# A change to a kernel

A Trainium2 kernel in Tile. Each change is traced through the code before it is run; then its result is given, and at the end why.

## The inputs

From the reference program:

~~~python
kernel_name = 'mk_conv_preact_d4_conv_nchw32_28bf94'
~~~

The reference program's inputs, by name, type and shape:

~~~text
x: float32 [16, 32, 128, 128]
L0_conv_A_a: float32 [128, 128]
L0_conv_A_m: float32 [128, 128]
L0_conv_beta: float32 [3]
L0_conv_W_add: float32 [128, 128]
L0_conv_W_mod: float32 [128, 128]
L0_conv_W1: float32 [128, 256]
L0_conv_b1: float32 [128]
L0_conv_w2: float32 [128]
L0_conv_b2: float32 [1]
L1_conv_offset_conv_w: float32 [18, 32, 3, 3]
L1_conv_offset_conv_b: float32 [18]
L1_conv_gn_offset_w: float32 [18]
L1_conv_gn_offset_b: float32 [18]
L1_conv_in_proj_w: float32 [36, 9]
L1_conv_conv1d_w: float32 [18, 4]
L1_conv_conv1d_b: float32 [18]
L1_conv_x_proj_w: float32 [33, 18]
L1_conv_dt_proj_w: float32 [18, 1]
L1_conv_dt_proj_b: float32 [18]
L1_conv_A_log: float32 [18, 16]
L1_conv_A_b_log: float32 [18, 16]
L1_conv_D_ssm: float32 [18]
L1_conv_out_proj_w: float32 [9, 18]
L1_conv_altho: float32 []
L1_conv_dsc_w: float32 [32, 32, 9, 1]
L1_conv_dsc_b: float32 [32]
L1_conv_gn_w: float32 [32]
L1_conv_gn_b: float32 [32]
L2_conv_weight: float32 [32, 32, 3, 3]
L2_conv_bias: float32 [32]
L3_conv_conv1_w: float32 [32, 160, 3, 3]
L3_conv_conv1_b: float32 [32]
L3_conv_conv2_w: float32 [32, 32, 3, 3]
L3_conv_conv2_b: float32 [32]
L3_conv_conv3_w: float32 [32, 32, 3, 3]
L3_conv_conv3_b: float32 [32]
L3_conv_conv4_w: float32 [32, 32, 3, 3]
L3_conv_conv4_b: float32 [32]
L3_conv_conv5_w: float32 [32, 32, 3, 3]
L3_conv_conv5_b: float32 [32]
L3_conv_conv6_w: float32 [32, 32, 3, 3]
L3_conv_conv6_b: float32 [32]
L3_conv_conv7_w: float32 [32, 32, 3, 3]
L3_conv_conv7_b: float32 [32]
L3_conv_deconv1_w: float32 [32, 32, 2, 2]
L3_conv_deconv1_b: float32 [32]
L3_conv_deconv2_w: float32 [32, 32, 2, 2]
L3_conv_deconv2_b: float32 [32]
L3_conv_deconv3_w: float32 [32, 32, 2, 2]
L3_conv_deconv3_b: float32 [32]
~~~

## The kernel

This version passes the check below. Parts that the changes do not touch are left out, as marked.

~~~python
import math
from contextlib import ExitStack
import numpy as np
import concourse.bass as bass
import concourse.tile as tile
from concourse import mybir
from concourse._compat import with_exitstack
F32 = mybir.dt.float32
AF = mybir.ActivationFunctionType
ALU = mybir.AluOpType
AX = mybir.AxisListType
PSUM = bass.MemoryType.PSUM
DRAM = bass.MemoryType.DRAM
P = 128
B, T, HW = 16, 32, 128
L = HW * HW
NG = B // 4
EPS = 1e-5
K9 = 9
DI = 18
NS = 16
CH = 512
def load(nc, pool, ap, tag):
    t = pool.tile(list(ap.shape), F32, name=tag, tag=tag)
    nc.sync.dma_start(t, ap)
    return t
def rstd_of(nc, pool, var, n, m, tag):
    r = pool.tile([n, m], F32, name=tag, tag=tag)
    nc.vector.tensor_scalar_add(r, var, EPS)
    nc.scalar.activation(r, r, AF.Sqrt)
    nc.vector.reciprocal(r, r)
    return r
def group_stats(nc, pool, psum, mv, avg, n, tag):
    pm = psum.tile([n, 2], F32, name=tag + "_pm", tag="gst")
    nc.tensor.matmul(pm[:, 0:1], avg, mv[:, 0:1], start=True, stop=True)
    mean = pool.tile([n, 1], F32, name=tag + "_m", tag="gs_m")
    nc.vector.tensor_copy(mean, pm[:, 0:1])
    d = pool.tile([n, 1], F32, name=tag + "_d", tag="gs_d")
    nc.vector.tensor_sub(d, mv[:, 0:1], mean)
    nc.vector.tensor_mul(d, d, d)
    nc.vector.tensor_add(d, d, mv[:, 1:2])
    pv = psum.tile([n, 2], F32, name=tag + "_pv", tag="gst")
    nc.tensor.matmul(pv[:, 0:1], avg, d, start=True, stop=True)
    return mean, pv[:, 0:1]
def pair_norm(nc, pool, psum, stats, pairavg, scale, bias, n, tag):
    mv = pool.tile([n, 2], F32, name=tag + "_mv", tag="pn_mv")
    nc.vector.bn_aggr(mv, stats)
    mean, var = group_stats(nc, pool, psum, mv, pairavg, n, tag)
    r = rstd_of(nc, pool, var, n, 1, "pn_r")
    nc.vector.tensor_copy(scale, r)
    nc.vector.tensor_scalar(bias, mean, r, -1.0, ALU.mult, ALU.mult)
def layer0(tc, w, x, x1, nb=B):
    nc = tc.nc
    with ExitStack() as ctx:
        cp = ctx.enter_context(tc.tile_pool(name="l0c", bufs=1))
        xp = ctx.enter_context(tc.tile_pool(name="l0x", bufs=2))
        wp = ctx.enter_context(tc.tile_pool(name="l0w", bufs=2))
        rp = ctx.enter_context(tc.tile_pool(name="l0r", bufs=3))
        sp = ctx.enter_context(tc.tile_pool(name="l0s", bufs=2))
        ps_s = ctx.enter_context(tc.tile_pool(name="l0ps", bufs=2, space=PSUM))
        ps_1 = ctx.enter_context(tc.tile_pool(name="l0p1", bufs=1, space=PSUM))
        xs = {}
        def fetch(b):
            xt = xp.tile([P, T, HW], F32, name="x", tag="x")
            for q in range(4):
                nc.sync.dma_start(
                    xt[:, 8 * q : 8 * q + 8],
                    x[b, 8 * q : 8 * q + 8].rearrange("t c d -> c t d"),
                )
            xs[b] = xt
# ... lines 71 to 81 left out
        zw = cp.tile([P, 63], F32, name="zw", tag="zw")
        nc.vector.memset(zw, 0.0)
        nc.sync.dma_start(zw[:, 31:32], w["w2"])
        nw2 = cp.tile([P, HW], F32, name="nw2", tag="nw2")
        nc.vector.tensor_scalar_mul(nw2, zw[:, 31:32].to_broadcast([P, HW]), -1.0)
        avg = cp.tile([P, P], F32, name="avg", tag="avg")
# ... lines 88 to 90 left out
        bm = cp.tile([P, 1], F32, name="bm", tag="bm")
# ... lines 92 to 100 left out
        def normalise(b):
            xt = xs[b]
            h = xp.tile([P, T, HW], F32, name="h", tag="h")
            sm = sp.tile([P, 16], F32, name="sm", tag="sm")
# ... lines 105 to 109 left out
            pm = ps_1.tile([P, 16], F32, name="pm", tag="tr")
            nc.tensor.matmul(pm, avg, sm, start=True, stop=True)
            nm = sp.tile([P, 16], F32, name="nm", tag="nm")
            nc.scalar.mul(nm, pm, -1.0)
            sq = sp.tile([P, 16], F32, name="sq", tag="sq")
# ... lines 115 to 119 left out
            pv = ps_1.tile([P, 16], F32, name="pv", tag="tr")
# ... lines 121 to 130 left out
        for b in range(nb):
# ... lines 132 to 135 left out
            for tt in range(T // 4):
                t0 = 4 * tt
                ptr = ps_1.tile([P, 4, HW], F32, name="ptr", tag="tr")
                for k in range(4):
                    nc.tensor.transpose(ptr[:, k], h[:, t0 + k], ident)
                hT = wp.tile([P, 4, HW], F32, name="hT", tag="hT")
                nc.scalar.copy(hT, ptr)
                hs = wp.tile([P, 4, HW], F32, name="hs", tag="hs")
# ... lines 144 to 149 left out
                pu = ps_s.tile([P, 4, HW], F32, name="pu", tag="pp")
                nc.tensor.matmul(pu, wu, hs, start=True, stop=True)
                pv = ps_s.tile([P, 4, HW], F32, name="pv", tag="pp")
                nc.tensor.matmul(pv, wv, hs, start=True, stop=True)
                su = wp.tile([P, 4, HW], F32, name="su", tag="su")
                nv = wp.tile([P, 4, HW], F32, name="nv", tag="nv")
# ... lines 156 to 159 left out
                pS = ps_s.tile([P, 4, HW], F32, name="pS", tag="pS")
                for i in range(32):
                    R = rp.tile([P, 4, 4, HW], F32, name="R", tag="R")
# ... lines 163 to 168 left out
                    for q in range(4):
                        nc.tensor.matmul(
                            pS[32 * q : 32 * q + 32], zw[:, 31 - i : 63 - i], R[:, q],
                            start=(i == 0), stop=False,
                            tile_position=(0, 32 * q), skip_group_check=True,
                        )
                for k in range(4):
# ... lines 176 to 178 left out
                G = wp.tile([P, 4, HW], F32, name="G", tag="G")
                nc.scalar.activation(G, pS, AF.Sigmoid, bias=b2)
                nc.vector.tensor_mul(G, G, aa.unsqueeze(1).to_broadcast([P, 4, HW]))
                pa = ps_1.tile([P, 4, HW], F32, name="pa", tag="pam")
                pm = ps_1.tile([P, 4, HW], F32, name="pmm", tag="pz")
                for k in range(4):
                    nc.tensor.matmul(pm[:, k], h[:, t0 + k], am, start=True, stop=True)
                mT = wp.tile([P, 4, HW], F32, name="mT", tag="mT")
# ... lines 187 to 189 left out
                aT = wp.tile([P, 4, HW], F32, name="aT", tag="aT")
                nc.scalar.copy(aT, pa)
                pz = ps_1.tile([P, 4, HW], F32, name="pz", tag="pz")
# ... lines 193 to 195 left out
                o = wp.tile([P, 4, HW], F32, name="o", tag="o")
                nc.vector.scalar_tensor_tensor(
                    o, h[:, t0 : t0 + 4], bet[:, 0:1], xt[:, t0 : t0 + 4], ALU.mult, ALU.add
                )
                nc.vector.tensor_add(o, o, pz)
                r0 = (b % 4) * T + t0
                nc.gpsimd.dma_start(
                    x1[b // 4][r0 : r0 + 4].rearrange("t (c d) -> c t d", d=HW), o
                )
                if tt == 3 and b + 1 < nb:
                    normalise(b + 1)
def clear_border(nc, t, n, m):
    nc.gpsimd.memset(t[:, 0], 0.0)
    nc.gpsimd.memset(t[:, n - 1], 0.0)
    nc.gpsimd.memset(t[:, 1 : n - 1, 0:1], 0.0)
    nc.gpsimd.memset(t[:, 1 : n - 1, m - 1 : m], 0.0)
def load_norm_padded(nc, pool, sp, psum, xg, pairavg, scale, bias, tag):
    hp = pool.tile([P, HW + 2, HW + 2], F32, name=tag, tag=tag)
    clear_border(nc, hp, HW + 2, HW + 2)
    for q in range(8):
        nc.sync.dma_start(
            hp[:, 1 + 16 * q : 17 + 16 * q, 1 : HW + 1],
            xg[:, 2048 * q : 2048 * q + 2048].rearrange("p (r c) -> p r c", c=HW),
        )
    st = sp.tile([P, 32, 6], F32, name=tag + "_st", tag="st32")
    for i in range(32):
        nc.vector.bn_stats(st[:, i], hp[:, 1 + 4 * i : 5 + 4 * i, 1 : HW + 1])
    pair_norm(nc, sp, psum, st, pairavg, scale, bias, P, tag)
    for q in range(4):
        v = hp[:, 1 + 32 * q : 33 + 32 * q, 1 : HW + 1]
        nc.vector.tensor_scalar(v, v, scale, bias, ALU.mult, ALU.add)
    return hp
def conv9(nc, ps, wt, src, r0, nr, nw):
    for t in range(9):
        dy, dx = divmod(t, 3)
        nc.tensor.matmul(
            ps, wt[:, t], src[:, r0 + dy : r0 + dy + nr, dx : dx + nw],
            start=(t == 0), stop=(t == 8),
        )
def layer1_offsets(tc, w, x1, tok, sb1, groups=range(NG)):
    nc = tc.nc
    with ExitStack() as ctx:
        cp = ctx.enter_context(tc.tile_pool(name="ac", bufs=1))
        hpool = ctx.enter_context(tc.tile_pool(name="ah", bufs=2))
        op = ctx.enter_context(tc.tile_pool(name="ao", bufs=1))
        sp = ctx.enter_context(tc.tile_pool(name="as", bufs=2))
        psum = ctx.enter_context(tc.tile_pool(name="ap", bufs=4, space=PSUM))
        psg = ctx.enter_context(tc.tile_pool(name="apg", bufs=2, space=PSUM))
        pairavg = load(nc, cp, w["pairavg"], "pairavg")
        wt = load(nc, cp, w["off_w"], "off_w")
        cols = load(nc, cp, w["off_cols"], "off_cols")
        for g in groups:
            hp = load_norm_padded(
                nc, hpool, sp, psg, x1[g], pairavg, sb1[:, g, 0:1], sb1[:, g, 1:2], "hp"
            )
            off = op.tile([40, L], F32, name="off", tag="off")
            st = sp.tile([40, 32, 6], F32, name="ost", tag="ost")
            for i in range(32):
                ps = psum.tile([40, 512], F32, name="ps", tag="ps")
                conv9(nc, ps, wt, hp, 4 * i, 4, HW)
                nc.scalar.activation(
                    off[:, 512 * i : 512 * i + 512].rearrange("p (h c r) -> p h r c", h=2, r=2),
                    ps.rearrange("p (h r c) -> p h r c", h=2, r=2),
                    AF.Identity, bias=cols[:, 0:1],
                )
                nc.vector.bn_stats(st[:, i], off[:, 512 * i : 512 * i + 512])
            sc = sp.tile([40, 1], F32, name="osc", tag="osc")
            bi = sp.tile([40, 1], F32, name="obi", tag="obi")
            pair_norm(nc, sp, psg, st, pairavg[:40, :40], sc, bi, 40, "on")
            nc.vector.tensor_mul(sc, sc, cols[:, 1:2])
            nc.vector.tensor_scalar(bi, bi, cols[:, 1:2], cols[:, 2:3], ALU.mult, ALU.add)
            for q in range(4):
                v = off[:, 4096 * q : 4096 * q + 4096]
                nc.scalar.activation(v, v, AF.Tanh, bias=bi, scale=sc)
            for b in range(4):
                r = ((4 * g + b) % 8) * K9
                nc.gpsimd.dma_start(tok[(4 * g + b) // 8][r : r + K9], off[10 * b : 10 * b + K9])
def layer1_scan(tc, w, tok, ymap, halves=(0, 1)):
    nc = tc.nc
    NR = 8 * K9
    NCH = L // CH
    with ExitStack() as ctx:
        cp = ctx.enter_context(tc.tile_pool(name="bc", bufs=1))
        wconv = load(nc, cp, w["m_in"], "m_in")
        cw = load(nc, cp, w["m_conv"], "m_conv")
        wc = cp.tile([NR, 2, 4, NR], F32, name="wc", tag="wc")
        for dh in range(2):
            nc.vector.tensor_mul(
                wc[:, dh], cw[:, dh], wconv[:, dh].unsqueeze(1).to_broadcast([NR, 4, NR])
            )
        wdt = load(nc, cp, w["m_x0"], "m_x0")
# ... lines 287 to 289 left out
        wbc = load(nc, cp, w["m_bc"], "m_bc")
        cols = load(nc, cp, w["m_cols"], "m_cols")
        wo = load(nc, cp, w["m_out"], "m_out")
        red = load(nc, cp, w["red"], "red")
# ... lines 294 to 299 left out
        a2 = cp.tile([NR, 1], F32, name="a2", tag="a2")
        nc.scalar.activation(a2, al, AF.Abs)
        nc.scalar.activation(a2, a2, AF.Exp, scale=-1.0)
        nc.vector.tensor_scalar_add(a2, a2, 1.0)
        nc.scalar.activation(a2, a2, AF.Ln)
        nc.vector.scalar_tensor_tensor(a2, al, 0.0, a2, ALU.max, ALU.add)
        nc.vector.tensor_scalar_max(a2, a2, 0.01)
        nc.vector.tensor_scalar_mul(wo, wo, a2)
        yp = ctx.enter_context(tc.tile_pool(name="by", bufs=1))
        for hb in halves:
            yacc = yp.tile([NR, L], F32, name="yacc", tag="yacc")
            with ExitStack() as c2:
                hd = c2.enter_context(tc.tile_pool(name="bh", bufs=2))
                sp = c2.enter_context(tc.tile_pool(name="bs", bufs=3))
                sst = c2.enter_context(tc.tile_pool(name="bst", bufs=2))
                dp = c2.enter_context(tc.tile_pool(name="bd", bufs=3, space=DRAM))
                ps2 = c2.enter_context(tc.tile_pool(name="bp", bufs=3, space=PSUM))
                def head(dr, c):
                    l0 = c * CH
                    yt = hd.tile([NR, CH + 6], F32, name="yt", tag="yt")
# ... lines 320 to 327 left out
                    for dh in range(2):
                        ps = ps2.tile([NR, CH], F32, name="psu", tag="mm")
# ... lines 330 to 334 left out
                        t = hd.tile([NR, CH], F32, name=f"u{dh}", tag=f"u{dh}")
                        nc.scalar.activation(t, ps, AF.Silu, bias=cols[:, dh, 0:1])
                        u.append(t)
                    for dh in range(2):
                        ps = ps2.tile([NR, CH], F32, name="psz", tag="mm")
# ... lines 340 to 342 left out
                        t = hd.tile([NR, CH], F32, name=f"z{dh}", tag=f"z{dh}")
# ... lines 344 to 346 left out
                    for i in range(2):
                        ps = ps2.tile([P, CH], F32, name="psbc", tag="mm")
# ... lines 349 to 352 left out
                        t = hd.tile([P, CH], F32, name=f"bc{i}", tag=f"bc{i}")
                        nc.scalar.copy(t, ps)
                        bc.append(t)
                    for dh in range(2):
                        ps = ps2.tile([NR, CH], F32, name="psdt", tag="mm")
# ... lines 358 to 361 left out
                        e = hd.tile([NR, CH], F32, name="e", tag="e")
                        nc.scalar.activation(e, ps, AF.Abs, bias=cols[:, dh, 1:2])
                        nc.scalar.activation(e, e, AF.Exp, scale=-1.0)
                        r = hd.tile([NR, CH], F32, name="r", tag="r")
# ... lines 366 to 369 left out
                        t = hd.tile([NR, 2, CH], F32, name=f"dt{dh}", tag=f"dt{dh}")
# ... lines 371 to 375 left out
                        m = dp.tile([NR, 2, CH], F32, name=f"dm{dh}", tag=f"dm{dh}")
# ... lines 377 to 379 left out
                for dr in range(2):
                    order = list(range(NCH)) if dr == 0 else list(range(NCH - 1, -1, -1))
                    state = sst.tile([P, DI], F32, name="state", tag="state")
                    nc.vector.memset(state, 0.0)
                    nxt = head(dr, order[0])
                    for n, c in enumerate(order):
                        yt, u, zs, dt, bc = nxt
                        gs = []
                        for dh in range(2):
                            py = ps2.tile([NR, CH], F32, name="py", tag="py")
                            for d9 in range(9):
                                d = 9 * dh + d9
                                dd = sp.tile([P, 2, CH], F32, name="dd", tag="dd", bufs=4)
# ... lines 393 to 395 left out
                                dA = sp.tile([P, CH], F32, name="dA", tag="dA")
# ... lines 397 to 399 left out
                                dB = sp.tile([P, CH], F32, name="dB", tag="dB")
                                nc.vector.tensor_mul(dB, bc[0], dd[:, 1])
                                hh = sp.tile([P, CH], F32, name="hh", tag="hh")
# ... lines 403 to 414 left out
                                hc = sp.tile([P, CH], F32, name="hc", tag="hc")
# ... lines 416 to 421 left out
                            t = hd.tile([NR, CH], F32, name=f"g{dh}", tag=f"g{dh}")
# ... lines 423 to 427 left out
                        po = ps2.tile([NR, CH], F32, name="po", tag="mm")
# ... lines 429 to 440 left out
            with tc.tile_pool(name="byt", bufs=1) as tp:
                yo = tp.tile([NR, HW, HW], F32, name="yo", tag="yo")
# ... lines 443 to 450 left out
def layer1_sample(tc, w, x1, x2, ymap, sb1, batches=range(B)):
    nc = tc.nc
    XB = 8
    HC = 4
    with ExitStack() as ctx:
        cp = ctx.enter_context(tc.tile_pool(name="cc", bufs=1))
        hpool = ctx.enter_context(tc.tile_pool(name="ch", bufs=1))
        fp = ctx.enter_context(tc.tile_pool(name="cf", bufs=4))
        yp = ctx.enter_context(tc.tile_pool(name="cy", bufs=3))
        op = ctx.enter_context(tc.tile_pool(name="co", bufs=1))
        xp = ctx.enter_context(tc.tile_pool(name="cx", bufs=1))
        sp = ctx.enter_context(tc.tile_pool(name="cs", bufs=2))
        psf = ctx.enter_context(tc.tile_pool(name="cpf", bufs=2, space=PSUM))
        pso = ctx.enter_context(tc.tile_pool(name="cpo", bufs=2, space=PSUM))
        psg = ctx.enter_context(tc.tile_pool(name="cpg", bufs=2, space=PSUM))
        dw = load(nc, cp, w["dsc_w"], "dsc_w")
        rows = load(nc, cp, w["dsc_rows"], "dsc_rows")
        ident = load(nc, cp, w["ident"], "ident")
        nrow = load(nc, cp, w["nrow"], "nrow")
        avg = cp.tile([P, P], F32, name="avg", tag="avg")
        nc.vector.memset(avg, 1.0 / P)
        h1, hg = None, None
        for b in batches:
            g, j = divmod(b, 4)
            if g != hg:
                h1, hg = hpool.tile([P, HW, HW], F32, name="h1", tag="h1"), g
# ... lines 477 to 485 left out
            xt = xp.tile([P, T, HW], F32, name="xt", tag="xt")
# ... lines 487 to 489 left out
            ob = op.tile([P, T, HW], F32, name="ob", tag="ob")
            feats = {}
            def features(n):
                ft = fp.tile([P, XB, K9 * T], F32, name="ft", tag="ft")
                for i in range(XB):
                    ps = psf.tile([P, K9 * T], F32, name="psf", tag="psf")
                    nc.tensor.matmul(
                        ps, h1[32 * j : 32 * j + 32, :, n * XB + i], dw[32 * j : 32 * j + 32],
                        start=True, stop=True,
                    )
                    nc.vector.tensor_scalar_mul(ft[:, i], ps, -1.0)
                feats[n] = ft
            po = None
            for n in range(HW // HC):
# ... lines 504 to 507 left out
                yb = yp.tile([P, K9, HC * HW], F32, name="yb", tag="yb")
# ... lines 509 to 514 left out
                if n % 4 == 0:
                    po = pso.tile([P, 4, HW], F32, name="po", tag="po")
# ... lines 517 to 525 left out
                if n % 4 == 3:
                    oc = yp.tile([P, 4, HW], F32, name="oc", tag="oc")
                    nc.scalar.copy(oc, po)
                    pt = pso.tile([P, 4, HC, T], F32, name="pt", tag="pt")
                    for m in range(4):
                        nc.tensor.transpose(
                            pt[:, m].rearrange("p c o -> p (c o)"), oc[:, m], ident
                        )
                    s = slice(c0 + HC - 16, c0 + HC)
                    nc.vector.tensor_add(
                        ob[:, :, s].rearrange("p o (m c) -> p o m c", c=HC),
                        pt.rearrange("p m c o -> p o m c"),
                        rows[:, 0].unsqueeze(2).unsqueeze(3).to_broadcast([P, T, 4, HC]),
                    )
            st = sp.tile([P, 8, 6], F32, name="st", tag="st")
            mv = sp.tile([P, 8, 2], F32, name="mv", tag="mv")
            for og in range(8):
                nc.vector.bn_stats(st[:, og], ob[:, 4 * og : 4 * og + 4])
                nc.vector.bn_aggr(mv[:, og], st[:, og])
            pm = psg.tile([P, 8], F32, name="pm", tag="pg")
            nc.tensor.matmul(pm, avg, mv[:, :, 0], start=True, stop=True)
            mean = sp.tile([P, 8], F32, name="mean", tag="mean")
            nc.vector.tensor_copy(mean, pm)
            d = sp.tile([P, 8], F32, name="d", tag="d")
# ... lines 550 to 552 left out
            pv = psg.tile([P, 8], F32, name="pv", tag="pg")
            nc.tensor.matmul(pv, avg, d, start=True, stop=True)
            r = rstd_of(nc, sp, pv, P, 8, "r8")
            sc = sp.tile([P, 8, 4], F32, name="sc", tag="sc")
            nc.vector.tensor_mul(
                sc, rows[:, 1].rearrange("p (a b) -> p a b", b=4),
                r.unsqueeze(2).to_broadcast([P, 8, 4]),
            )
            bi = sp.tile([P, 8, 4], F32, name="bi", tag="bi")
            nc.vector.tensor_mul(bi, sc, mean.unsqueeze(2).to_broadcast([P, 8, 4]))
            nc.vector.tensor_sub(bi, rows[:, 2].rearrange("p (a b) -> p a b", b=4), bi)
            scf = sc.rearrange("p a b -> p (a b)").unsqueeze(2).to_broadcast([P, T, HW])
            bif = bi.rearrange("p a b -> p (a b)").unsqueeze(2).to_broadcast([P, T, HW])
            nc.vector.tensor_add(xt, xt, bif)
            nc.vector.tensor_mul(ob, ob, scf)
            nc.vector.tensor_add(ob, ob, xt)
            nc.gpsimd.dma_start(
                x2[g][T * j : T * j + T].rearrange("o (r c) -> r o c", c=HW), ob
            )
def layer2(tc, w, x2, x3, sb3, groups=range(NG)):
    nc = tc.nc
    with ExitStack() as ctx:
        cp = ctx.enter_context(tc.tile_pool(name="dc", bufs=1))
        hpool = ctx.enter_context(tc.tile_pool(name="dh", bufs=2))
        xp = ctx.enter_context(tc.tile_pool(name="dx", bufs=2))
        sp = ctx.enter_context(tc.tile_pool(name="dsp", bufs=2))
        psum = ctx.enter_context(tc.tile_pool(name="dp", bufs=4, space=PSUM))
        psg = ctx.enter_context(tc.tile_pool(name="dpg", bufs=2, space=PSUM))
        pairavg = load(nc, cp, w["pairavg"], "pairavg")
        wt = load(nc, cp, w["l2_w"], "l2_w")
        bcol = load(nc, cp, w["l2_b"], "l2_b")
        for g in groups:
            sc = sp.tile([P, 1], F32, name="sc", tag="sc")
            bi = sp.tile([P, 1], F32, name="bi", tag="bi")
            hp = load_norm_padded(nc, hpool, sp, psg, x2[g], pairavg, sc, bi, "hp")
            st = sp.tile([P, 32, 6], F32, name="st3", tag="st3")
            for q in range(8):
                xs = xp.tile([P, 2048], F32, name="xs", tag="xs")
                nc.sync.dma_start(xs, x2[g][:, 2048 * q : 2048 * q + 2048])
                xo = xp.tile([P, 2048], F32, name="xo", tag="xo")
                for i in range(4):
                    ps = psum.tile([P, 512], F32, name="ps", tag="ps")
                    conv9(nc, ps, wt, hp, 16 * q + 4 * i, 4, HW)
                    v = slice(512 * i, 512 * i + 512)
                    nc.vector.scalar_tensor_tensor(
                        xo[:, v], ps, bcol, xs[:, v], ALU.add, ALU.add
                    )
                    nc.vector.bn_stats(st[:, 4 * q + i], xo[:, v])
                nc.scalar.dma_start(x3[g][:, 2048 * q : 2048 * q + 2048], xo)
            pair_norm(nc, sp, psg, st, pairavg, sb3[:, g, 0:1], sb3[:, g, 1:2], P, "n3")
def layer3_edges(tc, w, x3, p1, sb3, batches=range(B)):
    nc = tc.nc
    with ExitStack() as ctx:
        cp = ctx.enter_context(tc.tile_pool(name="ec", bufs=1))
        ap = ctx.enter_context(tc.tile_pool(name="ea", bufs=2))
        fp = ctx.enter_context(tc.tile_pool(name="ef", bufs=1))
        op = ctx.enter_context(tc.tile_pool(name="eo", bufs=2))
        sp = ctx.enter_context(tc.tile_pool(name="es", bufs=2))
        psum = ctx.enter_context(tc.tile_pool(name="ep", bufs=4, space=PSUM))
        psg = ctx.enter_context(tc.tile_pool(name="epg", bufs=2, space=PSUM))
        wt = load(nc, cp, w["c1_w"], "c1_w")
        bcol = load(nc, cp, w["c1_b"], "c1_b")
        selq = load(nc, cp, w["selq"], "selq")
        avg = cp.tile([P, P], F32, name="avg", tag="avg")
        nc.vector.memset(avg, 1.0 / P)
        cb = cp.tile([P, NG, 4, 2], F32, name="cb", tag="cb")
        for q in range(4):
            pq = psg.tile([P, NG, 2], F32, name="pq", tag="pg")
            nc.tensor.matmul(pq, selq[:, q], sb3, start=True, stop=True)
            nc.vector.tensor_copy(cb[:, :, q], pq)
        W1 = HW + 2
        for b in batches:
            g, j = divmod(b, 4)
            a = ap.tile([P, 36, W1], F32, name="a", tag="a")
            xg = x3[g][T * j : T * j + T].rearrange("c (r w) -> c r w", w=HW)
            nc.gpsimd.memset(a[0:32, 0:2, 1 : HW + 1], 0.0)
            nc.gpsimd.memset(a[96:128, 34:36, 1 : HW + 1], 0.0)
            for q in range(4):
                lo, hi = max(0, 32 * q - 2), min(HW, 32 * q + 34)
                o = lo - (32 * q - 2)
                nc.sync.dma_start(
                    a[32 * q : 32 * q + 32, o : o + hi - lo, 1 : HW + 1], xg[:, lo:hi]
                )
            v = a[:, :, 1 : HW + 1]
            nc.vector.tensor_scalar(v, v, cb[:, g, j, 0:1], cb[:, g, j, 1:2], ALU.mult, ALU.add)
            nc.scalar.copy(a[0:32, 1, 1 : HW + 1], a[0:32, 3, 1 : HW + 1])
            nc.scalar.copy(a[96:128, 34, 1 : HW + 1], a[96:128, 32, 1 : HW + 1])
            nc.scalar.copy(a[:, :, 0:1], a[:, :, 2:3])
            nc.scalar.copy(a[:, :, HW + 1 : HW + 2], a[:, :, HW - 1 : HW])
            def s(dy, dx):
                return a[:, 1 + dy : 35 + dy, 1 + dx : 1 + dx + HW]
            f = []
            for i in range(5):
                t = fp.tile([P, 34, W1], F32, name=f"f{i}", tag=f"f{i}")
# ... lines 647 to 650 left out
            V = nc.vector
# ... lines 652 to 667 left out
            mv = sp.tile([P, 5, 2], F32, name="mv", tag="mv")
            for i in range(5):
                st = sp.tile([P, 8, 6], F32, name="st", tag="st")
# ... lines 671 to 673 left out
            pm = psg.tile([P, 5], F32, name="pm", tag="pg")
            nc.tensor.matmul(pm, avg, mv[:, :, 0], start=True, stop=True)
            mean = sp.tile([P, 5], F32, name="mean", tag="mean")
            V.tensor_copy(mean, pm)
            d = sp.tile([P, 5], F32, name="d", tag="d")
# ... lines 679 to 681 left out
            pv = psg.tile([P, 5], F32, name="pv", tag="pg")
            nc.tensor.matmul(pv, avg, d, start=True, stop=True)
            r = sp.tile([P, 5], F32, name="r", tag="r")
# ... lines 685 to 694 left out
            pl = op.tile([P, 16, 64], F32, name="pl", tag="pl")
            for n in range(8):
                ps = psum.tile([P, 4, HW], F32, name="ps", tag="ps")
# ... lines 698 to 713 left out
def layer3_net(tc, w, x3, p1, out, sb3, groups=range(NG)):
    nc = tc.nc
    with ExitStack() as ctx:
        cp = ctx.enter_context(tc.tile_pool(name="fc", bufs=1))
        ap = ctx.enter_context(tc.tile_pool(name="fa", bufs=1))
        bp = ctx.enter_context(tc.tile_pool(name="fb", bufs=1))
        xp = ctx.enter_context(tc.tile_pool(name="fx", bufs=2))
        psum = ctx.enter_context(tc.tile_pool(name="fp", bufs=6, space=PSUM))
# ... lines 722 to 724 left out
        def conv_pool(i, src, n, dst):
            nr = 512 // n
            for q in range(n // nr):
                ps = psum.tile([P, nr, n], F32, name="ps", tag="ps")
                conv9(nc, ps, wc[i], src, nr * q, nr, n)
                m = bp.tile([P, nr // 2, n // 2], F32, name="m", tag="m", bufs=3)
# ... lines 731 to 738 left out
        def conv(i, src, n, dst):
            nr = min(n, 512 // n)
            for q in range(n // nr):
                ps = psum.tile([P, nr, n], F32, name="ps", tag="ps")
                conv9(nc, ps, wc[i], src, nr * q, nr, n)
                nc.scalar.activation(
                    dst[:, nr * q : nr * q + nr], ps, AF.Identity, bias=bb[:, i - 2 : i - 1]
                )
        def deconv(i, src, n, dst):
            nr = min(n, 512 // n)
            for q in range(n // nr):
                for pq in range(4):
                    a, c = divmod(pq, 2)
                    ps = psum.tile([P, nr, n], F32, name="ps", tag="ps")
# ... lines 753 to 761 left out
        def padded(pool, n, tag, bufs=1):
            t = pool.tile([P, n + 2, n + 2], F32, name=tag, tag=tag, bufs=bufs)
            clear_border(nc, t, n + 2, n + 2)
            return t
        for g in groups:
# ... lines 767 to 772 left out
            d1 = bp.tile([P, 16, 16], F32, name="d1", tag="d1")
# ... lines 774 to 776 left out
            d2 = bp.tile([P, 32, 32], F32, name="d2", tag="d2")
# ... lines 778 to 780 left out
            d3 = bp.tile([P, 64, 64], F32, name="d3", tag="d3")
# ... lines 782 to 784 left out
            for q in range(16):
                xs = xp.tile([P, 1024], F32, name="xs", tag="xs")
                nc.sync.dma_start(xs, x3[g][:, 1024 * q : 1024 * q + 1024])
                xn = xp.tile([P, 1024], F32, name="xn", tag="xn")
# ... lines 789 to 791 left out
                for i in range(2):
                    ps = psum.tile([P, 512], F32, name="ps", tag="ps")
# ... lines 794 to 806 left out
def network(ctx, tc, w, x, out):
    nc = tc.nc
    dram = ctx.enter_context(tc.tile_pool(name="scratch", bufs=1, space=DRAM))
    def scratch(shape, tag):
        return dram.tile(shape, F32, name=tag, tag=tag)
    x1 = [scratch([P, L], f"x1_{g}") for g in range(NG)]
    x2 = [scratch([P, L], f"x2_{g}") for g in range(NG)]
    x3 = [scratch([P, L], f"x3_{g}") for g in range(NG)]
    tok = [scratch([8 * K9, L], f"tok_{h}") for h in range(2)]
    ymap = [scratch([8 * K9, HW, HW], f"ymap_{h}") for h in range(2)]
    p1 = [scratch([P, 64, 64], f"p1_{g}") for g in range(NG)]
    keep = ctx.enter_context(tc.tile_pool(name="keep", bufs=1))
    sb1 = keep.tile([P, NG, 2], F32, name="sb1", tag="sb1")
    sb3 = keep.tile([P, NG, 2], F32, name="sb3", tag="sb3")
    layer0(tc, w, x, x1)
    layer1_offsets(tc, w, x1, tok, sb1)
    layer1_scan(tc, w, tok, ymap)
    layer1_sample(tc, w, x1, x2, ymap, sb1)
    layer2(tc, w, x2, x3, sb3)
    layer3_edges(tc, w, x3, p1, sb3)
    layer3_net(tc, w, x3, p1, out, sb3)
def _diag(a, n):
    i, o = a.shape[0], a.shape[-1]
    r = np.zeros((n * i,) + a.shape[1:-1] + (n * o,), a.dtype)
    for k in range(n):
        r[k * i : (k + 1) * i, ..., k * o : (k + 1) * o] = a
    return r
def _col(a, n):
    return np.tile(a, n)[:, None]
def pack(inp):
    f = np.float32
    w = {}
    i = {k.split("_", 2)[2]: v for k, v in inp.items() if k.startswith("L0_")}
    w["ident"] = np.eye(P, dtype=f)
    w["wu"] = i["W1"][:, :P].T
    w["wv"] = i["W1"][:, P:].T
    w["b1"] = i["b1"][:, None]
    w["b2"] = _col(i["b2"], P)
    w["w2"] = i["w2"][:, None]
    w["aa"] = i["A_a"].T
    w["am"] = i["A_m"].T
    w["wadd"] = i["W_add"].T
    w["wmod"] = i["W_mod"].T
    w["beta"] = np.tile(i["beta"], (P, 1))
    i = {k.split("_", 2)[2]: v for k, v in inp.items() if k.startswith("L1_")}
    w["pairavg"] = np.kron(np.eye(P // 2, dtype=f), np.full((2, 2), 0.5, f))
    ow = i["offset_conv_w"][:10].reshape(10, T, 9).transpose(1, 2, 0)
    w["off_w"] = _diag(ow, 4)
    w["off_cols"] = np.concatenate(
        [_col(i[k][:10], 4) for k in ("offset_conv_b", "gn_offset_w", "gn_offset_b")], 1
    )
    iw = i["in_proj_w"].reshape(4, 9, K9).transpose(2, 0, 1)
    w["m_in"] = _diag(iw, 8)
    cw = i["conv1d_w"].reshape(2, 9, 4).transpose(0, 2, 1)
    w["m_conv"] = np.tile(np.tile(cw, (1, 1, 8))[None], (72, 1, 1, 1))
    xw = i["x_proj_w"]
    x0 = np.broadcast_to(xw[0].reshape(2, 9).T[:, :, None, None], (9, 2, 2, 9))
    w["m_x0"] = _diag(x0, 8)
    w["m_dtw"] = np.tile(np.tile(i["dt_proj_w"].reshape(2, 9), (1, 8))[None], (72, 1, 1))
    bc = xw[1:].reshape(2, NS, 2, 9).transpose(3, 2, 0, 1)
    w["m_bc"] = _diag(bc, 8)
    w["m_cols"] = np.stack(
        [np.tile(i[k].reshape(2, 9), (1, 8)).T for k in ("conv1d_b", "dt_proj_b", "D_ssm")], 2
    )
    w["m_out"] = _diag(i["out_proj_w"].reshape(K9, 2, 9).transpose(2, 1, 0), 8)
    w["m_a"] = np.tile(np.stack([i["A_log"].T, i["A_b_log"].T], 1), (8, 1, 1))
    w["altho"] = np.tile(np.reshape(i["altho"], (1, 1)), (72, 1))
    red = np.zeros((NS, 9, 9), f)
    for d in range(9):
        red[:, d, d] = 1.0
    w["red"] = _diag(red, 8)
    cum = np.zeros((K9, K9), f)
    for k in range(K9):
        for m in range(min(k, 5), max(k, 3) + 1):
            if k != 4:
                cum[m, k] = 1.0
    w["cum"] = _diag(cum, 8)
    pat = 2 * np.arange(2)[:, None, None] + np.arange(2)[None, None, :] + np.zeros((1, HW, 1))
    w["rowpat"] = np.tile(pat.reshape(1, CH).astype(f), (72, 1))
    w["dsc_w"] = np.tile(i["dsc_w"][..., 0].transpose(1, 2, 0).reshape(T, K9 * T), (4, 1))
    w["dsc_rows"] = np.tile(np.stack([i["dsc_b"], i["gn_w"], i["gn_b"]])[None], (P, 1, 1))
    w["nrow"] = -np.arange(P, dtype=f)[:, None]
    def conv(a):
        return _diag(a.reshape(a.shape[0], a.shape[1], 9).transpose(1, 2, 0), 4)
    w["l2_w"] = conv(inp["L2_conv_weight"])
    w["l2_b"] = _col(inp["L2_conv_bias"], 4)
    i = {k.split("_", 2)[2]: v for k, v in inp.items() if k.startswith("L3_")}
    w["c1_w"] = np.stack([conv(i["conv1_w"][:, T * n : T * n + T]) for n in range(5)], 1)
    w["c1_b"] = _col(i["conv1_b"], 4)
    selq = np.zeros((4, T, 4, 4, T), f)
    for q in range(4):
        for c in range(T):
            selq[q, c, q, :, c] = 1.0
    w["selq"] = selq.reshape(P, 4, P)
    for n in range(2, 8):
        w[f"c{n}_w"] = conv(i[f"conv{n}_w"])
    for n in range(1, 4):
        w[f"d{n}_w"] = _diag(i[f"deconv{n}_w"].reshape(T, T, 4).transpose(0, 2, 1), 4)
    w["l3_b"] = np.concatenate(
        [_col(i[f"conv{n}_b"], 4) for n in range(2, 8)]
        + [_col(i[f"deconv{n}_b"], 4) for n in range(1, 4)], 1,
    )
    return {k: np.ascontiguousarray(v) for k, v in w.items()}
def kernel(**inputs):
    import concourse.bacc as bacc
    from concourse.bass_utils import run_bass_kernel_spmd
    inputs = {k: np.asarray(v) for k, v in inputs.items()}
    nc = bacc.Bacc("TRN2", target_bir_lowering=False, num_devices=1)
    arrays, aps = {}, {}
    for name, a in {"x": inputs["x"], **pack(inputs)}.items():
        arrays[f"in_{name}"] = np.ascontiguousarray(a)
        aps[name] = nc.dram_tensor(
            f"in_{name}", a.shape, mybir.dt.from_np(a.dtype), kind="ExternalInput"
        ).ap()
    out = nc.dram_tensor("out_0", (B, T, HW, HW), F32, kind="ExternalOutput").ap()
    with tile.TileContext(nc) as tc:
        network(tc, aps, aps["x"], out)
    r = run_bass_kernel_spmd(nc, [arrays], core_ids=[0])
    return r.results[0]["out_0"]
~~~

## The check

Each version is built for the chip and then run in the instruction-level simulator with its race detector on. The run must end, and the outputs must be finite and agree with the reference within bounds. A version can fail by a data race, a semaphore race, a deadlock, NaN or inf, wrong values, a read of memory that it has not written, or a refusal by the build. The simulator fills memory that was never written with NaN and refuses most reads of bytes that still belong to an earlier tile. Tile gives a tile its slot at its first write; tiles of one tag take their slots in the order in which the code first writes them, while other ready work may be reordered; a deadlock over slots is found when the kernel is built.

## Change 1, to the kernel above

~~~diff
--- before.py
+++ after.py
@@ -209,22 +209,6 @@
     nc.gpsimd.memset(t[:, n - 1], 0.0)
     nc.gpsimd.memset(t[:, 1 : n - 1, 0:1], 0.0)
     nc.gpsimd.memset(t[:, 1 : n - 1, m - 1 : m], 0.0)
-def load_norm_padded(nc, pool, sp, psum, xg, pairavg, scale, bias, tag):
-    hp = pool.tile([P, HW + 2, HW + 2], F32, name=tag, tag=tag)
-    clear_border(nc, hp, HW + 2, HW + 2)
-    for q in range(8):
-        nc.sync.dma_start(
-            hp[:, 1 + 16 * q : 17 + 16 * q, 1 : HW + 1],
-            xg[:, 2048 * q : 2048 * q + 2048].rearrange("p (r c) -> p r c", c=HW),
-        )
-    st = sp.tile([P, 32, 6], F32, name=tag + "_st", tag="st32")
-    for i in range(32):
-        nc.vector.bn_stats(st[:, i], hp[:, 1 + 4 * i : 5 + 4 * i, 1 : HW + 1])
-    pair_norm(nc, sp, psum, st, pairavg, scale, bias, P, tag)
-    for q in range(4):
-        v = hp[:, 1 + 32 * q : 33 + 32 * q, 1 : HW + 1]
-        nc.vector.tensor_scalar(v, v, scale, bias, ALU.mult, ALU.add)
-    return hp
 def conv9(nc, ps, wt, src, r0, nr, nw):
     for t in range(9):
         dy, dx = divmod(t, 3)
@@ -232,44 +216,89 @@
             ps, wt[:, t], src[:, r0 + dy : r0 + dy + nr, dx : dx + nw],
             start=(t == 0), stop=(t == 8),
         )
+def load_windows(nc, pool, xg, j, tag):
+    t = pool.tile([P, HW // 2, HW + 2], F32, name=tag, tag=tag)
+    n = HW // 2
+    nc.gpsimd.memset(t[:, :, 0:1], 0.0)
+    nc.gpsimd.memset(t[:, :, HW + 1 : HW + 2], 0.0)
+    nc.gpsimd.memset(t[0:32, 0, :], 0.0)
+    nc.gpsimd.memset(t[96:128, n - 1, :], 0.0)
+    rows = xg[T * j : T * j + T].rearrange("c (r w) -> c r w", w=HW)
+    for s in range(4):
+        lo, hi = (1, n) if s == 0 else (0, n - 1) if s == 3 else (0, n)
+        a = 2 * lo + s - 1
+        nc.sync.dma_start(
+            t[32 * s : 32 * s + 32, lo:hi, 1 : HW + 1], rows[:, a : a + 2 * (hi - lo) - 1 : 2]
+        )
+    return t
+def norm_windows(nc, sp, psum, t, avg, tag):
+    n = HW // 2
+    st = sp.tile([P, 16, 6], F32, name=tag + "_st", tag="st16")
+    for i in range(16):
+        nc.vector.bn_stats(st[:, i], t[:, 4 * i : 4 * i + 4, 1 : HW + 1])
+    sb = sp.tile([P, 2], F32, name=tag + "_sb", tag="nw_sb")
+    pair_norm(nc, sp, psum, st, avg, sb[:, 0:1], sb[:, 1:2], P, tag)
+    for q in range(2):
+        v = t[:, 32 * q : 32 * q + 32, 1 : HW + 1]
+        nc.vector.tensor_scalar(v, v, sb[:, 0:1], sb[:, 1:2], ALU.mult, ALU.add)
+    nc.gpsimd.memset(t[0:32, 0, :], 0.0)
+    nc.gpsimd.memset(t[96:128, n - 1, :], 0.0)
+    return sb
 def layer1_offsets(tc, w, x1, tok, sb1, groups=range(NG)):
     nc = tc.nc
+    NO = 3 * 32 + 10
     with ExitStack() as ctx:
         cp = ctx.enter_context(tc.tile_pool(name="ac", bufs=1))
-        hpool = ctx.enter_context(tc.tile_pool(name="ah", bufs=2))
+        hpool = ctx.enter_context(tc.tile_pool(name="ah", bufs=4))
         op = ctx.enter_context(tc.tile_pool(name="ao", bufs=1))
         sp = ctx.enter_context(tc.tile_pool(name="as", bufs=2))
         psum = ctx.enter_context(tc.tile_pool(name="ap", bufs=4, space=PSUM))
         psg = ctx.enter_context(tc.tile_pool(name="apg", bufs=2, space=PSUM))
-        pairavg = load(nc, cp, w["pairavg"], "pairavg")
-        wt = load(nc, cp, w["off_w"], "off_w")
+        avgw = load(nc, cp, w["avgw"], "avgw")
+        avgo = load(nc, cp, w["avgo"], "avgo")
+        selw = load(nc, cp, w["selw"], "selw")
+        wt = load(nc, cp, w["off_ww"], "off_ww")
         cols = load(nc, cp, w["off_cols"], "off_cols")
         for g in groups:
-            hp = load_norm_padded(
-                nc, hpool, sp, psg, x1[g], pairavg, sb1[:, g, 0:1], sb1[:, g, 1:2], "hp"
-            )
-            off = op.tile([40, L], F32, name="off", tag="off")
-            st = sp.tile([40, 32, 6], F32, name="ost", tag="ost")
-            for i in range(32):
-                ps = psum.tile([40, 512], F32, name="ps", tag="ps")
-                conv9(nc, ps, wt, hp, 4 * i, 4, HW)
-                nc.scalar.activation(
-                    off[:, 512 * i : 512 * i + 512].rearrange("p (h c r) -> p h r c", h=2, r=2),
-                    ps.rearrange("p (h r c) -> p h r c", h=2, r=2),
-                    AF.Identity, bias=cols[:, 0:1],
-                )
-                nc.vector.bn_stats(st[:, i], off[:, 512 * i : 512 * i + 512])
-            sc = sp.tile([40, 1], F32, name="osc", tag="osc")
-            bi = sp.tile([40, 1], F32, name="obi", tag="obi")
-            pair_norm(nc, sp, psg, st, pairavg[:40, :40], sc, bi, 40, "on")
+            hw = []
+            pc = psg.tile([P, 2], F32, name="pc", tag="pc", bufs=1)
+            for j in range(4):
+                t = load_windows(nc, hpool, x1[g], j, "hw")
+                sb = norm_windows(nc, sp, psg, t, avgw, f"w{j}")
+                nc.tensor.matmul(pc, selw[:, j], sb, start=(j == 0), stop=(j == 3))
+                hw.append(t)
+            nc.vector.tensor_copy(sb1[:, g], pc)
+            off = op.tile([P, L], F32, name="off", tag="off")
+            st = sp.tile([P, 32, 6], F32, name="ost", tag="ost")
+            nc.vector.memset(st, 0.0)
+            for i in range(16):
+                o = off[:, 1024 * i : 1024 * i + 1024]
+                ov = o.rearrange("p (h c r) -> p h c r", h=4, r=2)
+                for r in range(2):
+                    ps = psum.tile([P, 4, HW], F32, name="ps", tag="ps")
+                    for dx in range(3):
+                        for j in range(4):
+                            nc.tensor.matmul(
+                                ps[32 * j : 32 * j + 10], wt[:, r, dx],
+                                hw[j][:, 4 * i : 4 * i + 4, dx : dx + HW],
+                                start=(dx == 0), stop=(dx == 2), tile_position=(0, 32 * j),
+                            )
+                    nc.scalar.activation(
+                        ov[:NO, :, :, r], ps[:NO], AF.Identity, bias=cols[:NO, 0:1]
+                    )
+                for q in range(2):
+                    nc.vector.bn_stats(st[:NO, 2 * i + q], o[:NO, 512 * q : 512 * q + 512])
+            sc = sp.tile([P, 1], F32, name="osc", tag="osc")
+            bi = sp.tile([P, 1], F32, name="obi", tag="obi")
+            pair_norm(nc, sp, psg, st, avgo, sc, bi, P, "on")
             nc.vector.tensor_mul(sc, sc, cols[:, 1:2])
             nc.vector.tensor_scalar(bi, bi, cols[:, 1:2], cols[:, 2:3], ALU.mult, ALU.add)
             for q in range(4):
-                v = off[:, 4096 * q : 4096 * q + 4096]
-                nc.scalar.activation(v, v, AF.Tanh, bias=bi, scale=sc)
+                v = off[:NO, 4096 * q : 4096 * q + 4096]
+                nc.scalar.activation(v, v, AF.Tanh, bias=bi[:NO], scale=sc[:NO])
             for b in range(4):
                 r = ((4 * g + b) % 8) * K9
-                nc.gpsimd.dma_start(tok[(4 * g + b) // 8][r : r + K9], off[10 * b : 10 * b + K9])
+                nc.gpsimd.dma_start(tok[(4 * g + b) // 8][r : r + K9], off[32 * b : 32 * b + K9])
 def layer1_scan(tc, w, tok, ymap, halves=(0, 1)):
     nc = tc.nc
     NR = 8 * K9
@@ -573,33 +602,65 @@
     nc = tc.nc
     with ExitStack() as ctx:
         cp = ctx.enter_context(tc.tile_pool(name="dc", bufs=1))
-        hpool = ctx.enter_context(tc.tile_pool(name="dh", bufs=2))
+        hpool = ctx.enter_context(tc.tile_pool(name="dh", bufs=4))
         xp = ctx.enter_context(tc.tile_pool(name="dx", bufs=2))
         sp = ctx.enter_context(tc.tile_pool(name="dsp", bufs=2))
         psum = ctx.enter_context(tc.tile_pool(name="dp", bufs=4, space=PSUM))
         psg = ctx.enter_context(tc.tile_pool(name="dpg", bufs=2, space=PSUM))
-        pairavg = load(nc, cp, w["pairavg"], "pairavg")
-        wt = load(nc, cp, w["l2_w"], "l2_w")
+        avgw = load(nc, cp, w["avgw"], "avgw")
+        avg2 = load(nc, cp, w["avg2"], "avg2")
+        sel2 = load(nc, cp, w["sel2"], "sel2")
+        wt = load(nc, cp, w["l2_ww"], "l2_ww")
         bcol = load(nc, cp, w["l2_b"], "l2_b")
         for g in groups:
-            sc = sp.tile([P, 1], F32, name="sc", tag="sc")
-            bi = sp.tile([P, 1], F32, name="bi", tag="bi")
-            hp = load_norm_padded(nc, hpool, sp, psg, x2[g], pairavg, sc, bi, "hp")
-            st = sp.tile([P, 32, 6], F32, name="st3", tag="st3")
-            for q in range(8):
-                xs = xp.tile([P, 2048], F32, name="xs", tag="xs")
-                nc.sync.dma_start(xs, x2[g][:, 2048 * q : 2048 * q + 2048])
-                xo = xp.tile([P, 2048], F32, name="xo", tag="xo")
-                for i in range(4):
-                    ps = psum.tile([P, 512], F32, name="ps", tag="ps")
-                    conv9(nc, ps, wt, hp, 16 * q + 4 * i, 4, HW)
-                    v = slice(512 * i, 512 * i + 512)
-                    nc.vector.scalar_tensor_tensor(
-                        xo[:, v], ps, bcol, xs[:, v], ALU.add, ALU.add
-                    )
-                    nc.vector.bn_stats(st[:, 4 * q + i], xo[:, v])
-                nc.scalar.dma_start(x3[g][:, 2048 * q : 2048 * q + 2048], xo)
-            pair_norm(nc, sp, psg, st, pairavg, sb3[:, g, 0:1], sb3[:, g, 1:2], P, "n3")
+            pc = psg.tile([P, 2], F32, name="pc", tag="pc", bufs=1)
+            for pr in range(2):
+                hw = []
+                for j in range(2):
+                    t = load_windows(nc, hpool, x2[g], 2 * pr + j, "hw")
+                    norm_windows(nc, sp, psg, t, avgw, f"w{j}")
+                    hw.append(t)
+                xv = [
+                    a[64 * pr : 64 * pr + 64].rearrange("c (h r w) -> c r h w", r=2, w=HW)
+                    for a in (x2[g], x3[g])
+                ]
+                st = sp.tile([P, 16, 6], F32, name="st3", tag="st3")
+                for q in range(4):
+                    xs = xp.tile([P, 16, HW], F32, name="xs", tag="xs")
+                    for j in range(2):
+                        for r in range(2):
+                            p0 = 64 * j + 32 * r
+                            nc.sync.dma_start(
+                                xs[p0 : p0 + 32],
+                                xv[0][32 * j : 32 * j + 32, r, 16 * q : 16 * q + 16],
+                            )
+                    xo = xp.tile([P, 16, HW], F32, name="xo", tag="xo")
+                    for i in range(4):
+                        ps = psum.tile([P, 4, HW], F32, name="ps", tag="ps")
+                        r0 = 16 * q + 4 * i
+                        for dx in range(3):
+                            for j in range(2):
+                                nc.tensor.matmul(
+                                    ps[64 * j : 64 * j + 64], wt[:, dx],
+                                    hw[j][:, r0 : r0 + 4, dx : dx + HW],
+                                    start=(dx == 0), stop=(dx == 2), tile_position=(0, 64 * j),
+                                )
+                        v = xo[:, 4 * i : 4 * i + 4]
+                        nc.vector.scalar_tensor_tensor(
+                            v, ps, bcol, xs[:, 4 * i : 4 * i + 4], ALU.add, ALU.add
+                        )
+                        nc.vector.bn_stats(st[:, 4 * q + i], v)
+                    for j in range(2):
+                        for r in range(2):
+                            p0 = 64 * j + 32 * r
+                            nc.scalar.dma_start(
+                                xv[1][32 * j : 32 * j + 32, r, 16 * q : 16 * q + 16],
+                                xo[p0 : p0 + 32],
+                            )
+                sb = sp.tile([P, 2], F32, name="sb", tag="sb")
+                pair_norm(nc, sp, psg, st, avg2, sb[:, 0:1], sb[:, 1:2], P, "n3")
+                nc.tensor.matmul(pc, sel2[:, pr], sb, start=(pr == 0), stop=(pr == 1))
+            nc.vector.tensor_copy(sb3[:, g], pc)
 def layer3_edges(tc, w, x3, p1, sb3, batches=range(B)):
     nc = tc.nc
     with ExitStack() as ctx:
@@ -849,12 +910,6 @@
     w["wmod"] = i["W_mod"].T
     w["beta"] = np.tile(i["beta"], (P, 1))
     i = {k.split("_", 2)[2]: v for k, v in inp.items() if k.startswith("L1_")}
-    w["pairavg"] = np.kron(np.eye(P // 2, dtype=f), np.full((2, 2), 0.5, f))
-    ow = i["offset_conv_w"][:10].reshape(10, T, 9).transpose(1, 2, 0)
-    w["off_w"] = _diag(ow, 4)
-    w["off_cols"] = np.concatenate(
-        [_col(i[k][:10], 4) for k in ("offset_conv_b", "gn_offset_w", "gn_offset_b")], 1
-    )
     iw = i["in_proj_w"].reshape(4, 9, K9).transpose(2, 0, 1)
     w["m_in"] = _diag(iw, 8)
     cw = i["conv1d_w"].reshape(2, 9, 4).transpose(0, 2, 1)
@@ -888,7 +943,39 @@
     w["nrow"] = -np.arange(P, dtype=f)[:, None]
     def conv(a):
         return _diag(a.reshape(a.shape[0], a.shape[1], 9).transpose(1, 2, 0), 4)
-    w["l2_w"] = conv(inp["L2_conv_weight"])
+    eye2 = np.kron(np.eye(T // 2, dtype=f), np.ones((2, 2), f))
+    mid = np.zeros((4, T, 4, T), f)
+    mid[1:3] = (0.25 * eye2)[None, :, None, :]
+    w["avgw"] = mid.reshape(P, P)
+    selw = np.zeros((4, T, 4, 4, T), f)
+    for j in range(4):
+        selw[1, :, j, j] = np.eye(T, dtype=f)
+    w["selw"] = selw.reshape(P, 4, P)
+    avgo = np.zeros((4, 32, 4, 32), f)
+    for j in range(4):
+        avgo[j, :10, j, :10] = np.kron(np.eye(5, dtype=f), np.full((2, 2), 0.5, f))
+        avgo[j, 10:, j, 10:] = np.eye(22, dtype=f)
+    w["avgo"] = avgo.reshape(P, P)
+    avg2 = np.zeros((2, 2, T, 2, 2, T), f)
+    for j in range(2):
+        avg2[j, :, :, j] = (0.25 * eye2)[None, :, None, :]
+    w["avg2"] = avg2.reshape(P, P)
+    sel2 = np.zeros((2, 2, T, 2, 4, T), f)
+    for pr in range(2):
+        for j in range(2):
+            sel2[j, 0, :, pr, 2 * pr + j] = np.eye(T, dtype=f)
+    w["sel2"] = sel2.reshape(P, 2, P)
+    def window(a):
+        r = np.zeros((4, a.shape[1], 2, 3, a.shape[0]), f)
+        for row in range(2):
+            r[row : row + 3, :, row] = a.transpose(2, 1, 3, 0)
+        return r.reshape(4 * a.shape[1], 2, 3, a.shape[0])
+    w["off_ww"] = window(inp["L1_conv_offset_conv_w"][:10])
+    oc = np.zeros((4, 32, 3), f)
+    for n, k in enumerate(("offset_conv_b", "gn_offset_w", "gn_offset_b")):
+        oc[:, :10, n] = inp["L1_conv_" + k][:10]
+    w["off_cols"] = oc.reshape(P, 3)
+    w["l2_ww"] = window(inp["L2_conv_weight"]).transpose(0, 2, 1, 3).reshape(P, 3, 2 * T)
     w["l2_b"] = _col(inp["L2_conv_bias"], 4)
     i = {k.split("_", 2)[2]: v for k, v in inp.items() if k.startswith("L3_")}
     w["c1_w"] = np.stack([conv(i["conv1_w"][:, T * n : T * n + T]) for n in range(5)], 1)
~~~

### Trace

1. The diff, hunk by hunk.
- Hunk 1 removes `load_norm_padded` (tags `hp`, `st32`).
- Hunk 2 adds `load_windows` ([128,64,130], tag `hw`) and `norm_windows` (`st16`, `nw_sb`). It rewrites `layer1_offsets`: `hpool` bufs 4, PSUM tag `pc`, `ps` [128,4,128], `off` [128,L], `NO` = 106.
- Hunk 3 rewrites `layer2` with windows, `pc`, `xs`/`xo` [128,16,128] and `sb`.
- Hunk 4 drops `pairavg`, `off_w` and the old `off_cols` from `pack`.
- Hunk 5 adds `avgw`, `selw`, `avgo`, `avg2`, `sel2`, `off_ww`, a new `off_cols` and `l2_ww`.

2. Removed names. The printed readers of `load_norm_padded`, `w["pairavg"]`, `w["off_w"]` and `w["l2_w"]` are the two rewritten functions. `clear_border` and `conv9` stay for `layer3_net`. The left-out parts of `layer1_sample` and the layer 3 functions cannot be checked for these names. No hand-written waits leave with the removed block.

3. New keys in `pack`. `inp["L1_conv_offset_conv_w"]` against the old `i["offset_conv_w"]`: `k.split("_", 2)[2]` of "L1_conv_offset_conv_w" is "offset_conv_w". "L2_conv_weight" shows the middle word "conv" for layer 2; the L1 middle word is printed in the input list. The names are consistent with each other and with the input list.

4. Window rows in `load_windows`. Quadrant s, row h should hold image row 2h+s−1.
- s=0: lo=1, a=1, slice 1:126:2, 63 rows 1..125.
- s=1: a=0, 0:127:2, 64 rows 0..126.
- s=2: a=1, 1:128:2, 64 rows 1..127.
- s=3: hi=63, a=2, 2:127:2, 63 rows 2..126.
Counts match `lo:hi`. The missing `t[0:32, 0]` and `t[96:128, 63]` are memset, as are columns 0 and 129. Every byte of `t` has a writer.

5. `norm_windows`. Sixteen `bn_stats` of 4×128 cover the 64 rows. `avgw` is nonzero only for source quadrants 1 and 2, which together hold rows 0..127 once. Weight 0.25 over 2 quadrants × 2 channels gives the pair mean. In `group_stats`, `d` is finite on all partitions, so the zero weights contribute zero. The scaling turns the two padding rows into the bias, and the two final memsets zero them again. Columns 0 and 129 are outside `v`. The padding is right.

6. `pc` in `layer1_offsets`. The group opens at j=0 and closes at j=3, with `gst` matmuls between. Do their `start=True` flags clear its bits? The Trainium skill, "PSUM — Partial Sum Buffer", states that a first matmul clears written-bits in its own bank only. `pc` has its own tag and so its own bank. Banks: `ps` 4, `gst` 2, `pc` 1, total 7 of 8. `selw[1, :, j, j]` moves quadrant 1 into block j, the layout of `x1[g]`. `nw_sb` slots are freed by each matmul.

7. SBUF in `layer1_offsets`: `hw` 64×130×4 = 33,280 bytes, ×4 = 133,120; `off` 65,536; together 198,656. Constants: `avgw` 512, `avgo` 512, `selw` 2,048, `wt` 240, `cols` 12, total 3,324. `sp`: `st16` 768, `ost` 1,536, small tiles under 600 with padding. About 205,000 bytes against about 212,992. The old version held 135,200 + 65,536. It fits. Four `hw` tiles are live in four slots, and the next g takes a slot after the last conv matmul, so no slot cycle forms.

8. The conv matmuls. `ps[32*j : 32*j+10]` receives M=10 at column tiles 0, 32, 64, 96, each 512 fp32 in one bank. Each j has its own quadrant, so the four groups do not clear each other. `wt[:, r, dx]` carries dy = s−r for s in r..r+2, and output row 2h+r reads row 2h+r+dy−1 = 2h+s−1. The arithmetic is correct. The old loop in `layer0` passes `skip_group_check=True` for interleaved groups and these do not; whether the builder objects cannot be told from the printed lines.

9. Who writes what `ps[:NO]` reads? For g=0, i=0, r=0 the twelve matmuls write partitions 0–9, 32–41, 64–73 and 96–105. Then `nc.scalar.activation(ov[:NO, :, :, r], ps[:NO], AF.Identity, bias=cols[:NO, 0:1])` reads partitions 0–105. Partitions 10–31, 42–63 and 74–95 have no writer under this `ps` tile: `wt` has 10 columns, and no memset touches `ps`. The same skill page states that on the inactive partitions of a written quadrant the data is left untouched, so the matmul does not zero them. `nc.vector.memset(st, 0.0)` covers `st` only.

10. What do those 66 partitions hold? `layer0` has run first with full-partition PSUM tiles of 512 fp32: `pp` 2 banks, `pS` 2, `tr`, `pam` and `pz` 1 each, 7 banks. Four `ps` slots drawn from 8 banks overlap at least three of these. The bytes are therefore mostly those of an earlier tile, or never written in the one remaining bank. Either way the read at the first trip touches bytes that `ps` has not written, on every schedule, and the simulator refuses such a read of an earlier tile's bytes. Later trips (i=8, i=15) have the same gap, since no `ps` ever writes those partitions.

11. If the first slot were the untouched bank and the read went through, NaN would enter `off`, then `st[:NO]`, then `mv`. The `avgo` matmul contracts over all 128 partitions, and 0×NaN is NaN, so partitions 0–9 would be spoiled too. The next `ps` slot would still meet stale bytes before that matmul.

12. Layout of `off`. Chunk i of 1024 is (h=4, c, r=2), the same (pair, column, row) order as the old `"p (h c r)"` with h=2 per 512. `off[32*b : 32*b+9]` matches the new placement. Partitions 106–127 of `st` are zero, giving variance 0 and a finite rstd through `EPS`.

13. `layer2`. `wt[:, dx]` is [128, 64] ordered (r, o), so `ps[64*j : 64*j+64]` is fully written and `ps` has no gap. Partition 64j+32r+o matches `p0`. For q=3, i=3, r0=60 and rows 60:64 end the tile. `xv` slices 64·pr+32·j, batch 2pr+j. `bcol` repeats every 32. `avg2` averages 2 row parities × 2 channels at 0.25, and `sel2` places batch 2pr+j. The SBUF inputs `bcol` and `xs` both start at partition 0. Banks 7; SBUF about 133,120 + 32,768 plus small tiles. This function closes clean.

14. Weighing. The certain fault is the read of `ps[:NO]` in `layer1_offsets` at its first conv tile, where 66 partitions were never written by that tile. It ranks above NaN, which follows only later. A builder refusal of the interleaved groups would come earlier, but it rests on behaviour the printed lines do not show. The forecast is a refused read of unwritten or stale PSUM.

Verdict before the run: it reads memory that it has not written, or goes out of bounds (chance of passing: 4 in 100).

### Result

The version read memory that it had not written, or went out of bounds.

~~~text
RuntimeError: Attempt to read data for psum tensor ps_33837 (id: 938) accessed memory that's potentially conflicting with
  - pu_33356 (line 150, id: 923)
~~~

## Trying a fix

Step 9 found it: `ps_33837` (id 938) is the conv tile whose `ps[:NO]` read includes unwritten partitions. `pu_33356` (id 923, line 150) is the `layer0` tile left there. The repair makes every matmul write its whole quadrant from zero-padded weights; `layer2` already fills both its 64-partition halves.

~~~diff
--- before.py
+++ after.py
@@ -280,5 +280,5 @@
                         for j in range(4):
                             nc.tensor.matmul(
-                                ps[32 * j : 32 * j + 10], wt[:, r, dx],
+                                ps[32 * j : 32 * j + 32], wt[:, r, dx],
                                 hw[j][:, 4 * i : 4 * i + 4, dx : dx + HW],
                                 start=(dx == 0), stop=(dx == 2), tile_position=(0, 32 * j),
@@ -971,5 +971,7 @@
             r[row : row + 3, :, row] = a.transpose(2, 1, 3, 0)
         return r.reshape(4 * a.shape[1], 2, 3, a.shape[0])
-    w["off_ww"] = window(inp["L1_conv_offset_conv_w"][:10])
+    ow = np.zeros((32, T, 3, 3), f)
+    ow[:10] = inp["L1_conv_offset_conv_w"][:10]
+    w["off_ww"] = window(ow)
     oc = np.zeros((4, 32, 3), f)
     for n, k in enumerate(("offset_conv_b", "gn_offset_w", "gn_offset_b")):
~~~

Four matmuls of 32 columns now write all 128 partitions of `ps`, so partitions 0 to 105 are defined. The padding rows become zero, and their `cols` entries are zero too. `wt` grows from 240 to 768 bytes, which leaves SBUF near 206,000 of about 212,800 bytes. The interleaved starts stay in separate quadrants, as in `layer0`. The remaining risk is a second fault in `layer2`, which the failed run did not reach. Chance of passing: 87 in 100.

The patched version produced NaN or inf.

~~~text
NonfiniteError: on_mv_34319 has 22 nan elements, 17.1875%
~~~

### A second try, on top of the first

The first fault is gone, and one that it hid now shows. `on_mv_34319` is the `mv` of `pair_norm` called with tag `"on"`. 17.1875% is 22 of 128, one column as read by the matmul in `group_stats`. With `NO` = 3 * 32 + 10 = 106, `bn_stats` writes `st[:NO]`, so partitions 106 to 127, exactly 22, keep the zeros of `nc.vector.memset(st, 0.0)`. Zeroed records likely carry a count of zero, and `bn_aggr` then divides zero by zero; the trace took that for variance 0. The change brought in both lines. The repair supplies real records there: `NO = P`. The padded weights fill `ps` and `off_cols` is zero beyond its ten rows, so those partitions hold finite zeros. `norm_windows` and `layer2` already cover all 128 partitions with `bn_stats`.

~~~diff
--- before.py
+++ after.py
@@ -247,5 +247,5 @@
 def layer1_offsets(tc, w, x1, tok, sb1, groups=range(NG)):
     nc = tc.nc
-    NO = 3 * 32 + 10
+    NO = P
     with ExitStack() as ctx:
         cp = ctx.enter_context(tc.tile_pool(name="ac", bufs=1))
~~~

Every partition of `st` now gets 32 true records, so the 22 spare ones aggregate to mean 0 and variance 0, and `EPS` keeps their rstd finite. `cols` then scales them to zero. No tile grows, since `off`, `ps` and `st` were already 128 partitions tall, and the token DMAs still take rows `32 * b : 32 * b + K9`. What remains is `layer2`, which no run has shown to be reached. Chance of passing: 90 in 100.

The patched version passed the check.

The run confirms both patches together: `ps` is fully written and `st` holds real records throughout. `NO = P` alone was not run, nor was the patched version run on a chip. The patch cures both faults. It gives up the trim to 106 partitions and leaves `nc.vector.memset(st, 0.0)` redundant. Another place, not run, is `pair_norm` with 106 for `n` and operands cut to `[:NO]`. The zero count of the second try stays an inference.

## Why change 1 failed

Two rules decide the case. The first is stated with the check: most reads of bytes that still belong to an earlier tile are refused. Before the change nothing was left open, because `conv9` wrote all 40 partitions of `ps` and the activation read those 40.

The second comes from the run of the first try: statistics records that are only memset to zero do not aggregate to finite values; the 22 aggregates that the message counts are NaN. Each partition whose aggregate is read needs valid records, which here come from `bn_stats`. The original called `pair_norm` with 40, the number of partitions that `bn_stats` had filled.

Harm on a chip is unsettled for both faults. For the first, the Trainium skill, "PSUM — Partial Sum Buffer", says that unwritten partitions keep their old data and that PSUM contents persist from the previous kernel. Finite leftovers would be cut off by the zeros in `avgo`; a NaN leftover would spread through that matmul.

The trace in hindsight. Step 9 decided the first fault, and step 10 named `pp`, the tag of `pu`, among the likely earlier owners.

Step 12 is contradicted by the run of the first try: the zeroed `st` gave NaN on partitions 106–127, not "variance 0 and a finite rstd through `EPS`". The refused read had hidden this second fault.

The results settle further doubts. The build accepted the interleaved groups without `skip_group_check` (step 8), and the patched version keeps them and passes. The `L1_conv_` keys exist, as step 3 has it. No removed name broke the build in left-out lines (step 2). The pass also bears out the values and space of `layer2` (step 13).

Step 11's path, NaN out of an untouched bank, was not run; the patched version lacks it, as every partition of `ps` is written.

To carry over. When several narrow matmul outputs are packed at 32-partition offsets in one PSUM tile and evacuated by one wide read, list the partitions written and the partitions read. A matmul with 10 weight columns writes 10 partitions and leaves the data in the rest of its quadrant as it was. Make the same list for statistics: a memset to zero defines the bytes but is no valid record for `bn_aggr`.
